# A change to a kernel

A Trainium2 kernel in raw Bass. Each change is traced through the code before it is run; then its result is given, and at the end why.

## The inputs

From the reference program:

~~~python
kernel_name = 'mk_seq_preln_d1_jaxref_r4_cf9b87'
~~~

The reference program's inputs, by name, type and shape:

~~~text
L0_attn_input_tensor: float32 [4, 1024, 256]
L0_attn_ln_gamma: float32 [256]
L0_attn_ln_beta: float32 [256]
L0_attn_W_in: float32 [256, 1160]
L0_attn_b_in: float32 [1160]
L0_attn_A_log: float32 [8]
L0_attn_D_skip: float32 [8]
L0_attn_dt_bias: float32 [8]
L0_attn_W_out: float32 [512, 256]
L0_attn_b_out: float32 [256]
L0_ffn_Wr: float32 [8, 256]
L0_ffn_br: float32 [8]
L0_ffn_Wl1: float32 [8, 256, 1024]
L0_ffn_bl1: float32 [8, 1024]
L0_ffn_Wl2: float32 [8, 512, 256]
L0_ffn_bl2: float32 [8, 256]
L0_ffn_biases_N: float32 [8]
~~~

## The kernel

This version passes the check below. Parts that the changes do not touch are left out, as marked.

~~~python
from contextlib import ExitStack
import concourse.bass as bass
from concourse import mybir
# ... lines 4 to 9 stand in the diff
AX_X = mybir.AxisListType.X
P = 128
D = 256
DK = D // P
INNER = 512
FB = INNER // P
HEADS = 8
HD = INNER // HEADS
STATE = 64
PROJ = 2 * INNER + 2 * STATE + HEADS
# ... lines 20 to 22 left out
CPS = SEQ // P
GC = 4
GT_ = GC * P
EPS = 1e-5
NE = 8
HID = 512
TOPK = 2
CHOICES = TOPK * CHUNKS
TILES = (TOPK * TOKENS + NE * (P - 1)) // P + 1
EB = 2 * HID + D
# ... lines 33 to 40 stand in the diff
    def did(self, ins):
        self.n += 1
        ins.then_inc(self.sem, 1)
        return self.n
    def wait(self, n=None):
        n = self.n if n is None else n
        self.eng.wait_ge(self.sem, self.per_round * self.r + (self.base + n) if self.per_round else self.base + n)
    def link(self, ins):
# ... lines 49 to 55 stand in the diff
            return c.enter_context(nc.sbuf_tensor(name, shape, dt))
        consts = {
            "ident": sb("ident", [P, P]), "le": sb("le", [P, P]), "gt": sb("gt", [P, P]),
# ... lines 59 to 68 stand in the diff
            "gather": sb("gather", [P, TPAD], U32), "scatter": sb("scatter", [P, TILES], U32),
# ... lines 70 to 80 stand in the diff
        return ctx.enter_context(nc.semaphore(name))
# ... lines 82 to 93 stand in the diff
    bouts = sb("bouts", [P, D])
    scratch, scratched = sb("scratch", [1, 2]), sem("scratched")
    xi, xr = sb("xi", [P, 2, GC, D]), sb("xr", [P, 2, GC, D])
    x1, u0 = sb("x1", [P, GC, D]), sb("u0", [P, GC, D])
# ... lines 98 to 113 stand in the diff
    st3, mv3, ve3, rs3 = sb("st3", [P, 6]), sb("mv3", [P, 2]), sb("ve3", [P, 1]), sb("rs3", [P, 1])
# ... lines 115 to 122 stand in the diff
    a_full, a_free, bd_ready, sp_ready, a_ready, sil_ready = (
        sem(n) for n in ("a_full", "a_free", "bd_ready", "sp_ready", "a_ready", "sil_ready"))
    segr_ready, seg_full, l_ready, g_full, gm_ready, m_ready = (
        sem(n) for n in ("segr_ready", "seg_full", "l_ready", "g_full", "gm_ready", "m_ready"))
    x_full, xs_ready, dtx_ready, wx_ready, dxs_ready = (
        sem(n) for n in ("x_full", "xs_ready", "dtx_ready", "wx_ready", "dxs_ready"))
    n_full, st_ready, yi_full, ye_full, y_ready, yt_full, gate_ready, o_full, xp_ready = (
        sem(n) for n in ("n_full", "st_ready", "yi_full", "ye_full", "y_ready", "yt_full", "gate_ready", "o_full",
                         "xp_ready"))
    stats3, rstd3, xf_ready, xft_full, xft_ready, sc_full, sc_ready = (
        sem(n) for n in ("stats3", "rstd3", "xf_ready", "xft_full", "xft_ready", "sc_full", "sc_ready"))
    dve_did, act_did, pool_did = sem("dve_did"), sem("act_did"), sem("pool_did")
    xg_dram = x.rearrange("(g c p) d -> g p c d", p=P, c=GC)
    zero_rows = out[TOKENS:TOKENS + P, :]
    NLOADS = 13
    def par(c):
        return c % 2
    def gpar(c):
        return (c // GC) % 2, c % GC
    def cnt(s, c):
        return s * CPS + (c + 1)
    def gcnt(s, g, per=1):
        return s * (2 * per) + per * (g + 1)
    block = ctx.enter_context(nc.Block())
    @block.sync
    def _(sp):
        def load_x(g_dram, half_):
            sp.dma_start(xi[:, half_], g_dram).then_inc(x_in[half_], 16)
# ... lines 151 to 166 stand in the diff
                    g = c // GC
                    sp.wait_ge(xr_ready, gcnt(s, g))
                    load_x(xg_dram[bass.ds(2 * s + (g + 2), 1)].rearrange("a p c d -> (a p) c d"), g)
                if 1 <= c <= CPS:
                    n = c - 1
                    sp.wait_ge(xp_ready, cnt(s, n))
                    sp.dma_start(out[bass.ds(s * SEQ + n * P, P), :], xp[:, par(n)]) \
                        .then_inc(xp_stored[par(n)], 16)
                    sp.wait_ge(xf_ready, cnt(s, n))
                    sp.dma_start(xf_dram[bass.ds(s * SEQ + n * P, P), :], xf[:, par(n)]) \
                        .then_inc(xf_stored[par(n)], 16)
        with sp.Fori(0, BATCH - 1) as s:
            body(s, False)
        body(BATCH - 1, True)
        for k in range(2):
# ... lines 182 to 188 stand in the diff
        pool.memset(wx[:, 0, 0:D], 0.0).then_inc(cleared, 1)
        for t, v in ((ident, 0.0), (le, 1.0), (gt, 1.0), (lt, 1.0), (ones, 1.0), (half, -0.5)):
            steps0.did(pool.memset(t[:], v))
        steps0.wait()
        for t, op, base, mult, step, fill in ((ident, ALU.not_equal, 0, 1, -1, 1.0), (le, ALU.is_ge, 0, -1, 1, 0.0),
                                              (gt, ALU.is_gt, 0, 1, -1, 0.0), (lt, ALU.is_gt, 0, -1, 1, 0.0)):
# ... lines 195 to 197 left out
        def rstd(dst, src, n, ready, value, done):
            pool.wait_ge(ready, value)
            pool.tensor_tensor(dst, src, half[:, 0:n], ALU.pow).then_inc(done, 1)
        def residual(s, g, steps, a, b):
            h = g % 2
            pool.wait_ge(x1_ready, gcnt(s, g))
            steps.link(pool.tensor_tensor(xr[:, h, a:b], xi[:, h, a:b], x1[:, a:b], ALU.add))
            ins = pool.tensor_tensor(xr[:, h, a:b], xr[:, h, a:b],
                                     bouts[:].unsqueeze(1).to_broadcast([P, b - a, D]), ALU.add)
            if b == GC:
                ins.then_inc(xr_ready, 1)
        def segment(s, n):
            h, k = gpar(n)
# ... lines 211 to 219 stand in the diff
            return t.unsqueeze(2).to_broadcast([P, HEADS, HD])
        def scaled(s, n):
            h, k = gpar(n)
            pool.wait_ge(xs_ready, cnt(s, n))
            pool.tensor_tensor(heads(dtx[:, par(n)]), heads(xs[:, par(n)]), per_head(dt[:, h, k]), ALU.mult) \
# ... lines 225 to 227 left out
            pool.wait_ge(a_free, gcnt(s, n // GC - 1, RING) + (GROUP_PRODUCTS.index("cum") + 3))
            pool.wait_ge(dtx_ready, cnt(s, n))
# ... lines 230 to 232 left out
        steps = Steps(pool, pool_did)
        rstd(rs1[:], ve1[:], GC, stats1, 1, rstd1)
        pool.wait_ge(c_load, 16 * NLOADS)
# ... lines 236 to 238 left out
        pool.wait_ge(c_const, 16)
        scaled(0, 0)
        def body(s, nxt):
            steps = Steps(pool, pool_did, base=1, per_round=POOL_LINKS, r=s)
            for c in range(CPS + 1):
                ahead = c < CPS - 1 or (nxt and c == CPS - 1)
                g = c // GC + 1
# ... lines 246 to 258 stand in the diff
        with pool.Fori(0, BATCH - 1) as s:
            body(s, True)
        body(BATCH - 1, False)
    @block.scalar
    def _(act):
        act.sem_inc(a_free, 2)
        act.sem_inc(xft_ready, 1)
        act.sem_inc(sc_ready, 1)
        for k in range(2):
            act.sem_inc(xp_stored[k], 16)
            act.sem_inc(xf_stored[k], 16)
        act.wait_ge(c_load, 16 * NLOADS)
# ... lines 271 to 276 stand in the diff
                if what not in parts:
                    continue
                src = pa[k % 2]
                if what != "bd":
# ... lines 281 to 287 stand in the diff
                    act.activation(spa[:], bd[:, h, :, STATE:], ACT.Abs).then_inc(act_did, 1)
                    act.activation(spr[:], bd[:, h, :, STATE:], ACT.Relu).then_inc(a_free, 1)
                    act.wait_ge(act_did, gcnt(s, g - 1, 2) + 2)
# ... lines 291 to 299 stand in the diff
                        .then_inc(a_free, 1)
                else:
                    f = int(what[1])
                    act.wait_ge(sil_ready, gcnt(s, g - 1, FB) + (f + 1))
                    act.activation(zh[:, f % 2], src[:], ACT.Identity, bias=bzh[:, f:f + 1], scale=0.5)
                    act.activation(th[:, f % 2], src[:], ACT.Tanh, bias=bzh[:, f:f + 1], scale=0.5) \
                        .then_inc(a_free, 1)
        def decay(s, n):
            act.wait_ge(seg_full, cnt(s, n))
# ... lines 309 to 314 stand in the diff
                .then_inc(xft_ready, 1)
            act.wait_ge(sc_full, cnt(s, n))
            act.activation(scores[:, bass.ds(s * CPS + n, 1)], ps[1][:, 0:NE].unsqueeze(1), ACT.Identity) \
                .then_inc(sc_ready, 1)
        group(0, 0, GROUP_PRODUCTS)
# ... lines 320 to 332 stand in the diff
            body(s, True)
        body(BATCH - 1, False)
    @block.vector
    def _(dve):
# ... lines 337 to 339 left out
        dve.wait_ge(nega_ready, 1)
        dve.wait_ge(masks, 10)
# ... lines 342 to 349 left out
        def normalise(dst, src, mv, rs, done):
            for k in range(GC):
                ins = dve.tensor_scalar(dst[:, k], src[:, k], mv[:, k, 0:1], rs[:, k:k + 1], ALU.subtract, ALU.mult)
            ins.then_inc(done, 1)
# ... lines 354 to 356 left out
        def first_norm(s, g, steps):
            dve.wait_ge(rstd1, gcnt(s, g))
            if not (isinstance(s, int) and 2 * s + g == 0):
                dve.wait_ge(xr_ready, gcnt(s, g - 1))
            normalise(x1, xi[:, g % 2], mv1, rs1, x1_ready)
            dve.wait_ge(x1_ready, gcnt(s, g))
            stats(x1, ve2, mv2, steps, stats2)
        def second_norm(s, g):
            dve.wait_ge(rstd2, gcnt(s, g))
# ... lines 366 to 377 stand in the diff
            dve.tensor_tensor(bd[:, g % 2], pa[0][:, 0:n].rearrange("p (c n) -> p c n", c=GC),
                              bdts[:].unsqueeze(1).to_broadcast([P, GC, STATE + HEADS]), ALU.add).then_inc(bd_ready, 1)
        def silu(s, g):
            for f in range(FB):
                dve.wait_ge(a_free, gcnt(s, g - 1, RING) + (GROUP_PRODUCTS.index(f"z{f}") + 3))
                dve.scalar_tensor_tensor(sil[:, g % 2, f], th[:, f % 2], 1.0, zh[:, f % 2], ALU.add, ALU.mult) \
                    .then_inc(sil_ready, 1)
# ... lines 385 to 393 stand in the diff
                              gm[:, par(n)].unsqueeze(1).to_broadcast([P, HEADS, P]), ALU.mult).then_inc(m_ready, 1)
        def state(s, n, steps):
            h, k = gpar(n)
            dve.wait_ge(n_full, s * (CPS - 1) + (n + 1))
            if n == 0:
                dve.tensor_copy(hst[:, 1], pg[0:STATE, :]).then_inc(st_ready, 1)
# ... lines 400 to 402 left out
            steps.link(dve.tensor_tensor(new.rearrange("p (h d) -> p h d", h=HEADS),
                                         hst[:, par(n)].rearrange("p (h d) -> p h d", h=HEADS),
                                         ex[0:STATE, h, 2, k].unsqueeze(2).to_broadcast([STATE, HEADS, HD]), ALU.mult))
            dve.tensor_tensor(new, new, pg[0:STATE, :], ALU.add).then_inc(st_ready, 1)
        def gate(s, n):
# ... lines 408 to 415 stand in the diff
            dve.wait_ge(o_full, cnt(s, n))
            dve.wait_ge(xp_stored[par(n)], s * (8 * CPS) + 16 * (n // 2 + 1))
            dve.tensor_tensor(xp[:, par(n)], po[:, 0:D], xr[:, h, k], ALU.add).then_inc(xp_ready, 1)
            dve.wait_ge(xp_ready, cnt(s, n))
            a = steps.did(dve.bn_stats(st3[:], xp[:, par(n)]))
# ... lines 421 to 424 left out
        def last_norm(s, n):
            dve.wait_ge(rstd3, cnt(s, n))
            dve.wait_ge(xf_stored[par(n)], s * (8 * CPS) + 16 * (n // 2 + 1))
            dve.tensor_scalar(xf[:, par(n)], xp[:, par(n)], mv3[:, 0:1], rs3[:], ALU.subtract, ALU.mult) \
                .then_inc(xf_ready, 1)
        def output(s, n, steps):
            h, k = gpar(n)
            dve.wait_ge(yi_full, cnt(s, n))
            dve.wait_ge(dxs_ready, cnt(s, n))
            yy = y[:, par(n)]
            if n:
                dve.wait_ge(ye_full, s * (CPS - 1) + n)
                steps.link(dve.tensor_tensor(yy.rearrange("p (h d) -> p h d", h=HEADS),
                                             po[:].rearrange("p (h d) -> p h d", h=HEADS),
                                             ex[:, h, 0, k].unsqueeze(2).to_broadcast([P, HEADS, HD]), ALU.mult))
                steps.link(dve.tensor_tensor(yy, py[:], yy, ALU.add))
                dve.tensor_tensor(yy, yy, dxs[:, par(n)], ALU.add).then_inc(y_ready, 1)
# ... lines 442 to 456 stand in the diff
            steps = Steps(dve, dve_did, base=base, per_round=per_round, r=s)
            for c in range(CPS):
# ... lines 459 to 525 stand in the diff
                    for j, m in enumerate((le, gt, ones)):
                        ins = pe.matmul(dst[:, j * n:(j + 1) * n], m[:], aa[:, h].rearrange("p c n -> p (c n)"),
                                        start=True, stop=True)
# ... lines 529 to 562 stand in the diff
            pe.wait_ge(gm_ready, cnt(s, n))
            pe.matmul(pg[0:STATE, :], bd[:, h, k, 0:STATE], wx[:, par(n)], start=True, stop=True).then_inc(n_full, 1)
        def transposed(s, n):
            pe.wait_ge(y_ready, cnt(s, n))
            for f in range(FB):
                ins = pe.transpose(py[:, f * P:(f + 1) * P], y[:, par(n), f * P:(f + 1) * P], ident[:])
            ins.then_inc(yt_full, 1)
# ... lines 570 to 577 stand in the diff
            pe.wait_ge(dtx_ready, cnt(s, n))
            for hh in range(HEADS):
                ins = pe.matmul(py[:, hh * HD:(hh + 1) * HD], lm[:, par(n), hh], dtx[:, par(n), hh * HD:(hh + 1) * HD],
                                start=True, stop=True)
            ins.then_inc(yi_full, 1)
        def across(s, n):
            h, k = gpar(n)
            pe.wait_ge(st_ready, s * (CPS - 1) + n)
            pe.wait_ge(xp_ready, cnt(s, n - 1))
            pe.matmul(po[:], ct[:, h, k * P:(k + 1) * P], hst[:, par(n)], start=True, stop=True).then_inc(ye_full, 1)
        def turn_xf(s, n, exps):
            pe.wait_ge(xf_ready, cnt(s, n))
            pe.wait_ge(l_ready, cnt(s, exps))
            pe.wait_ge(sc_ready, s * CPS + (n + 1))
            for d in range(DK):
                ins = pe.transpose(ps[0][:, d * P:(d + 1) * P], xf[:, par(n), d * P:(d + 1) * P], ident[:])
            ins.then_inc(xft_full, 1)
        def router(s, n):
            pe.wait_ge(xft_ready, s * CPS + (n + 2))
            for d in range(DK):
                ins = pe.matmul(ps[1][:, 0:NE], xft[:, par(n), d], wrs[:, d], start=d == 0, stop=d == DK - 1)
            ins.then_inc(sc_full, 1)
# ... lines 600 to 602 left out
        def body(s, nxt):
            for c in range(CPS):
                ahead = c < CPS - 1 or nxt
# ... lines 606 to 609 left out
                if ahead:
                    inner_x(s, c + 1)
                    scores_cb(s, c + 1)
                if c:
                    out_proj(s, c - 1)
# ... lines 615 to 625 stand in the diff
            out_proj(s, CPS - 1)
            turn_xf(s, CPS - 2, CPS if nxt else CPS - 1)
            router(s, CPS - 2)
            turn_xf(s, CPS - 1, CPS if nxt else CPS - 1)
            router(s, CPS - 1)
# ... lines 631 to 638 stand in the diff
        return ctx.enter_context(nc.semaphore(name))
    lt, ones = consts["lt"], consts["ones"]
    te = [P, CHUNKS, NE]
# ... lines 642 to 650 left out
    before = [sb("before0", te), sb("before1", te)]
# ... lines 652 to 663 left out
    hot_r = sb("hot_r", [P, RINGS, P])
    named = sb("named", [P, 2, TILES])
    empty, dest = sb("empty", [P, TILES]), sb("dest", [P, TILES])
# ... lines 667 to 674 stand in the diff
    @block.sync
    def _(sp):
# ... lines 677 to 689 stand in the diff
                                        (iota_r[:], [[1, P]], 0, 0), (iota_t[:], [[1, TILES]], 0, 0),
                                        (token1[:], [[0, TOPK], [P, CHUNKS]], 1, 1), (spare[:], [[0, 1]], TOKENS + 1, 1)):
            pool.iota(t, pattern=pattern, base=start, channel_multiplier=mult,
                      allow_small_or_imprecise_dtypes=True).then_inc(iotas, 1)
        pool.memset(tab["gather"][:, TILES:], 0)
        pool.memset(tab["expert"][:, TILES:], 0).then_inc(iotas, 1)
        pool.wait_ge(iotas, 7)
        pool.wait_ge(tf_ready, 1)
        pool.tensor_tensor(hot_t[:, :, 0], hot_t[:, :, 0],
                           token1[:].rearrange("p k c -> p (k c)").unsqueeze(2).to_broadcast([P, CHOICES, TILES]),
                           ALU.mult).then_inc(id_ready, 1)
    @block.scalar
    def _(act):
        act.wait_ge(e_in, 1)
        act.activation(wts[:], wts[:], ACT.Exp).then_inc(e_out, 1)
    @block.vector
    def _(dve):
        steps = Steps(dve, did)
# ... lines 708 to 712 left out
        dve.wait_ge(b_in, 16)
# ... lines 714 to 717 left out
        dve.tensor_copy(eb3[:, 2], eb_rest[:]).then_inc(b_out, 1)
        dve.wait_ge(rows_in, 32)
        do(dve.tensor_tensor(scores[:], scores[:], per_expert(brs), ALU.add))
        do(dve.tensor_reduce(top[:], scores[:], AX_X, ALU.max))
        dve.tensor_tensor(wts[:], scores[:], per_chunk(top[:]), ALU.subtract).then_inc(e_in, 1)
        do(dve.tensor_tensor(biased[:], scores[:], per_expert(bns), ALU.add))
        dve.wait_ge(iotas, 7)
# ... lines 725 to 732 left out
        dve.tensor_tensor(chosen[:], pick[:, 0], pick[:, 1], ALU.add).then_inc(chosen_ready, 1)
        dve.wait_ge(e_out, 1)
# ... lines 735 to 743 left out
        dve.wait_ge(counted, 1)
        do(dve.tensor_copy(before[0][:], pt[:, 0:CHUNKS * NE].rearrange("p (c e) -> p c e", e=NE)))
        src, far = 0, 1
        while far < CHUNKS:
# ... lines 748 to 750 left out
            src, far = 1 - src, 2 * far
# ... lines 752 to 779 left out
        dve.tensor_tensor(hot_t[:, :, 1], hot_t[:, :, 0],
                          val[:].rearrange("p k c -> p (k c)").unsqueeze(2).to_broadcast([P, CHOICES, TILES]),
                          ALU.mult).then_inc(tf_ready, 1)
# ... lines 783 to 799 left out
    def _(pe):
        flat = chosen[:].rearrange("p c e -> p (c e)")
        pe.wait_ge(chosen_ready, 1)
        pe.matmul(pr[:, 0:CHUNKS * NE], lt[:], flat, start=True, stop=True)
        pe.matmul(pt[:, 0:CHUNKS * NE], ones[:], flat, start=True, stop=True).then_inc(counted, 1)
# ... lines 805 to 810 left out
def experts(nc, ctx, consts, tab, w1s, w2s, b3, xf_dram, out):
    def sb(name, shape, dt=F32):
        return ctx.enter_context(nc.sbuf_tensor(name, shape, dt))
    def sem(name):
        return ctx.enter_context(nc.semaphore(name))
    def bank(name):
        return ctx.enter_context(nc.psum_tensor(name, [P, 512], F32))
# ... lines 818 to 831 left out
        sem(n) for n in ("start", "ig_ready", "gathered_", "xt_full", "xt_ready", "e_a_full", "h_full", "tanh_ready", "hh_ready",
                         "ht_full", "ht_ready", "y_full", "wt_ready", "yw_ready", "is_ready", "ones_ready",
                         "sg_ready"))
# ... lines 835 to 871 left out
    def _(act):
# ... lines 873 to 876 left out
        def tanh(i, j):
            act.wait_ge(a_full, UNROLL * i + (j + 1))
            act.activation(tg[:, j % 2], pa_[j % 2][:], ACT.Tanh, scale=0.5).then_inc(tanh_ready, 1)
        def ht_copy(i, j):
            act.wait_ge(ht_full, UNROLL * i + (j + 1))
            act.activation(ht[:, j % 2].rearrange("p f t -> p (f t)"), pht[:], ACT.Identity).then_inc(ht_ready, 1)
# ... lines 883 to 896 left out
    def _(dve):
        dve.memset(ones3[:], 1.0).then_inc(ones_ready, 1)
        def swiglu(i, j):
            b = j % 2
            dve.wait_ge(tanh_ready, UNROLL * i + (j + 1))
            dve.scalar_tensor_tensor(sg[:, b], tg[:, b], 1.0, pa_[b][:], ALU.add, ALU.mult).then_inc(sg_ready, 1)
            dve.wait_ge(sg_ready, UNROLL * i + (j + 1))
            dve.wait_ge(h_full, UNROLL * i + (j + 1))
            dve.scalar_tensor_tensor(hh[:, b], sg[:, b], 0.5, pb_[b][:], ALU.mult, ALU.mult).then_inc(hh_ready, 1)
        def weigh(i, j):
            b = j % 2
            dve.tensor_copy(wt[:, b:b + 1], tab["weight"][:, bass.ds(UNROLL * i + j, 1)]).then_inc(wt_ready, 1)
# ... lines 909 to 912 left out
            dve.tensor_scalar(yw[:, b], pyy[:, 0:D], wt[:, b:b + 1], None, ALU.mult).then_inc(yw_ready, 1)
# ... lines 914 to 924 left out
    def _(pe):
        pe.sem_inc(xt_full, 1)
        pe.wait_ge(ones_ready, 1)
        def transpose_x(i, j, guard=True):
# ... lines 929 to 932 left out
            for d in range(DK):
                ins = pe.transpose(pxt[:, d * P:(d + 1) * P], xg[:, k, d * P:(d + 1) * P], ident[:])
            ins.then_inc(xt_full, 1)
        def expert(i, j):
            return pe.value_load(tab["expert"][0:1, bass.ds(UNROLL * i + j, 1)], min_val=0, max_val=NE - 1)
        def up(i, j, half, guard=True):
# ... lines 939 to 943 left out
            dst = (pa_[b], pb_[b])[half]
            pe.matmul(dst[:], ones3[:], b3[:, bass.ds(e * EB + half * HID, HID)], start=True, stop=False)
            for d in range(DK):
                ins = pe.matmul(dst[:], xt[:, b, d],
                                w1s[:, bass.ds(e, 1), d, half * HID:(half + 1) * HID]
                                .rearrange("p a n -> p (a n)"), start=False, stop=d == DK - 1)
            ins.then_inc((a_full, h_full)[half], 1)
        def transpose_h(i, j):
# ... lines 952 to 955 left out
            for f in range(FB):
                ins = pe.transpose(pht[:, f * P:(f + 1) * P], hh[:, b, f * P:(f + 1) * P], ident[:])
            ins.then_inc(ht_full, 1)
        def down(i, j):
# ... lines 960 to 965 left out
            for f in range(FB):
                ins = pe.matmul(pyy[:, 0:D], ht[:, b, f], w2s[:, bass.ds(e, 1), f].rearrange("p a n -> p (a n)"),
                                start=False, stop=f == FB - 1)
            ins.then_inc(y_full, 1)
# ... lines 970 to 988 left out
def kernel(**inputs):
# ... lines 990 to 996 left out
    b_in, w_in = arr("attn_b_in"), arr("attn_W_in")
    n_b = 2 * INNER
    w_in = np.concatenate([w_in[:, :n_b], w_in[:, n_b + STATE:n_b + 2 * STATE], w_in[:, n_b:n_b + STATE],
                           w_in[:, n_b + 2 * STATE:]], axis=1)
    laid = {
        "x": arr("attn_input_tensor").reshape(TOKENS, D),
# ... lines 1003 to 1009 stand in the diff
        "dtb": arr("attn_dt_bias").reshape(1, HEADS), "bout": arr("attn_b_out").reshape(1, D),
        "wr": blocks(arr("ffn_Wr").T), "br": arr("ffn_br").reshape(1, NE), "bn": arr("ffn_biases_N").reshape(1, NE),
        "w1": arr("ffn_Wl1").reshape(NE, DK, P, 2 * HID).transpose(2, 0, 1, 3),
        "w2": arr("ffn_Wl2").reshape(NE, FB, P, D).transpose(2, 0, 1, 3),
        "eb": np.concatenate([arr("ffn_bl1"), arr("ffn_bl2")], axis=1).reshape(P, NE * EB // P),
# ... lines 1015 to 1020 left out
    build(nc, out=out, **aps)
    r = run_bass_kernel_spmd(nc, [{"in_" + k: v for k, v in laid.items()}], core_ids=[0])
    return r.results[0]["out_rows"][:TOKENS].reshape(BATCH, SEQ, D)
~~~

## The check

Each version is built for the chip and then run in the instruction-level simulator with its race detector on. The run must end, and the outputs must be finite and agree with the reference within bounds. A version can fail by a data race, a semaphore race, a deadlock, NaN or inf, wrong values, a read of memory that it has not written, or a refusal by the build. The simulator fills memory that was never written with NaN and refuses most reads of bytes that still belong to an earlier tile.

## Change 1, to the kernel above

~~~diff
--- before.py
+++ after.py
@@ -4,6 +4,7 @@
 ALU = mybir.AluOpType
 ACT = mybir.ActivationFunctionType
 F32 = mybir.dt.float32
+F32R = mybir.dt.float32r
 BF16 = mybir.dt.bfloat16
 I32 = mybir.dt.int32
 U32 = mybir.dt.uint32
@@ -33,8 +34,8 @@
 UNROLL = 4
 AHEAD = 3
 TPAD = TILES + AHEAD + 1
-RING = 10
-GROUP_PRODUCTS = ["u0", "u1", "bd", "bt", "ct", "cum", "z0", "z1", "z2", "z3"]
+GROUP_PRODUCTS = ["u0", "u1", "bd", "cb", "cum", "z0", "z1", "z2", "z3"]
+RING = len(GROUP_PRODUCTS)
 class Steps:
     def __init__(self, eng, sem, base=0, per_round=0, r=0):
         self.eng, self.sem, self.base, self.per_round, self.r, self.n = eng, sem, base, per_round, r, 0
@@ -49,7 +50,11 @@
         self.wait(self.did(ins))
 def wait_here(eng, scratch):
     eng.tensor_tensor(scratch[:, 0:1], scratch[:, 1:2], scratch[:, 1:2], ALU.add)
-def build(nc, x, win, wout, gam, bet, bz, bbc, bx, bdt, alog, dskip, dtb, bout, wr, br, bn, w1, w2, eb, out):
+def split_matmul(pe, dst, lhs, rhs, start, stop):
+    pe.matmul(dst, lhs[1], rhs[0], start=start, stop=False)
+    pe.matmul(dst, lhs[0], rhs[1], start=False, stop=False)
+    return pe.matmul(dst, lhs[0], rhs[0], start=False, stop=stop)
+def build(nc, x, win, wout, gam, bet, bz, bcb, bx, bdt, alog, dskip, dtb, bout, wr, br, bn, w1, w2, eb, out):
     xf_dram = nc.dram_tensor("xf_dram", (TOKENS, D), F32, kind="Internal").ap()
     with ExitStack() as ctx:
         def sb(name, shape, dt=F32, c=ctx):
@@ -59,10 +64,10 @@
             "lt": sb("lt", [P, P]), "ones": sb("ones", [P, P]), "half": sb("half", [P, 8]),
         }
         scores = sb("scores", [P, CHUNKS, NE])
+        with ExitStack() as c:
+            mamba(nc, c, consts, scores, xf_dram, x, win, wout, gam, bet, bz, bcb, bx, bdt, alog, dskip, dtb,
+                  bout, wr, out)
         w1s = sb("w1s", [P, NE, DK, 2 * HID])
-        with ExitStack() as c:
-            mamba(nc, c, consts, scores, w1s, xf_dram, x, win, wout, gam, bet, bz, bbc, bx, bdt, alog, dskip, dtb,
-                  bout, wr, w1, out)
         w2s = sb("w2s", [P, NE, FB, D])
         b3 = sb("b3", [3, NE * EB], BF16)
         tab = {
@@ -70,11 +75,11 @@
             "weight": sb("weight", [P, TILES]), "expert": sb("expert", [1, TPAD], I32),
         }
         with ExitStack() as c:
-            route(nc, c, consts, scores, tab, w2s, b3, w2, eb, br, bn)
+            route(nc, c, consts, scores, tab, w1s, w2s, b3, w1, w2, eb, br, bn)
         with ExitStack() as c:
             experts(nc, c, consts, tab, w1s, w2s, b3, xf_dram, out)
-def mamba(nc, ctx, consts, scores, w1s, xf_dram, x, win, wout, gam, bet, bz, bbc, bx, bdt, alog, dskip, dtb, bout,
-          wr, w1, out):
+def mamba(nc, ctx, consts, scores, xf_dram, x, win, wout, gam, bet, bz, bcb, bx, bdt, alog, dskip, dtb, bout,
+          wr, out):
     def sb(name, shape, dt=F32):
         return ctx.enter_context(nc.sbuf_tensor(name, shape, dt))
     def sem(name):
@@ -82,12 +87,13 @@
     def bank(name):
         return ctx.enter_context(nc.psum_tensor(name, [P, 512], F32))
     ident, le, gt, lt, ones, half = (consts[k] for k in ("ident", "le", "gt", "lt", "ones", "half"))
-    wins = sb("wins", [P, DK, PROJ])
-    wouts = sb("wouts", [P, FB, D])
+    winp = [sb(f"win_{n}", [P, DK, PROJ], F32R) for n in ("high", "low")]
+    woutp = [sb(f"wout_{n}", [P, FB, D], F32R) for n in ("high", "low")]
+    gtr = sb("gtr", [P, P], F32R)
     wrs = sb("wrs", [P, DK, NE])
     gams, bets = sb("gams", [P, DK]), sb("bets", [P, DK])
     bzs, bzh = sb("bzs", [P, FB]), sb("bzh", [P, FB])
-    bbcs = sb("bbcs", [STATE, 2])
+    bcbs = sb("bcbs", [2 * STATE, 1])
     bxs = sb("bxs", [P, INNER])
     bdts, dtbs = sb("bdts", [P, STATE + HEADS]), sb("dtbs", [P, HEADS])
     alogs, nega, dsk = sb("alogs", [P, HEADS]), sb("nega", [P, HEADS]), sb("dsk", [P, HEADS])
@@ -98,16 +104,21 @@
     st = sb("st", [P, GC, 6])
     mv1, mv2 = sb("mv1", [P, GC, 2]), sb("mv2", [P, GC, 2])
     ve1, ve2, rs1, rs2 = (sb(n, [P, GC]) for n in ("ve1", "ve2", "rs1", "rs2"))
-    ut = sb("ut", [P, 2, DK, GT_])
+    ut = sb("ut", [P, DK, GT_])
+    utp = [sb(f"ut_{n}", [P, 2, DK, GT_], F32R) for n in ("high", "low")]
     zh, th = sb("zh", [P, 2, GT_]), sb("th", [P, 2, GT_])
     sil = sb("sil", [P, 2, FB, GT_])
     bt, ct = sb("bt", [STATE, 2, GT_]), sb("ct", [STATE, 2, GT_])
     bd = sb("bd", [P, 2, GC, STATE + HEADS])
     spa, spe, spl, spr = (sb(n, [P, GC, HEADS]) for n in ("spa", "spe", "spl", "spr"))
     dt, aa = sb("dt", [P, 2, GC, HEADS]), sb("aa", [P, 2, GC, HEADS])
+    aap = [sb(f"aa_{n}", [P, 2, GC, HEADS], F32R) for n in ("high", "low")]
     ex = sb("ex", [P, 2, 3, GC, HEADS])
-    xs, dtx, wx, dxs, y, gT = (sb(n, [P, 2, INNER]) for n in ("xs", "dtx", "wx", "dxs", "y", "gT"))
-    segr, lm = sb("segr", [P, 2, HEADS, P]), sb("lm", [P, 2, HEADS, P])
+    xs, dtx, wx, dxs, y = (sb(n, [P, 2, INNER]) for n in ("xs", "dtx", "wx", "dxs", "y"))
+    gT = sb("gT", [P, INNER])
+    gTp = [sb(f"gT_{n}", [P, 2, INNER], F32R) for n in ("high", "low")]
+    segr = [sb(f"segr_{n}", [P, HEADS, P], F32R) for n in ("high", "low")]
+    lm = sb("lm", [P, 2, HEADS, P])
     gm = sb("gm", [P, 2, P])
     hst = sb("hst", [STATE, 2, INNER])
     xp, xf, xft = sb("xp", [P, 2, D]), sb("xf", [P, 2, D]), sb("xft", [P, 2, DK, P])
@@ -115,8 +126,14 @@
     pa = [bank("pa0"), bank("pa1")]
     ps = [bank("ps0"), bank("ps1")]
     px, pg, py, po = bank("px"), bank("pg"), bank("py"), bank("po")
-    c_const, c_load, c_w1, masks = sem("c_const"), sem("c_load"), sem("c_w1"), sem("masks")
-    cleared, nega_ready = sem("cleared"), sem("nega_ready")
+    raw = sil[:].rearrange("p a f t -> p (a f t)")
+    win_raw = raw[:, 0:DK * PROJ].rearrange("p (d n) -> p d n", d=DK)
+    wout_raw = raw[:, DK * PROJ:DK * PROJ + FB * D].rearrange("p (f n) -> p f n", f=FB)
+    c_const, c_load, masks = sem("c_const"), sem("c_load"), sem("masks")
+    cleared, nega_ready, high_ready, parts_ready = (
+        sem(n) for n in ("cleared", "nega_ready", "high_ready", "parts_ready"))
+    ut_ready, uh_ready, ul_ready, ah_ready, gt_ready, gh_ready = (
+        sem(n) for n in ("ut_ready", "uh_ready", "ul_ready", "ah_ready", "gt_ready", "gh_ready"))
     x_in, xp_stored, xf_stored = ([sem(f"{n}{k}") for k in range(2)] for n in ("x_in", "xp_stored", "xf_stored"))
     stats1, rstd1, x1_ready, xr_ready, stats2, rstd2, u0_ready = (
         sem(n) for n in ("stats1", "rstd1", "x1_ready", "xr_ready", "stats2", "rstd2", "u0_ready"))
@@ -151,16 +168,14 @@
         def row(a):
             return a.partition_broadcast(P)
         load_x(xg_dram[0], 0)
-        for dst, src in ((gams[:], gam), (bets[:], bet), (wins[:, :, 0:PROJ], win), (bzs[:], bz), (bbcs[:], bbc),
+        for dst, src in ((gams[:], gam), (bets[:], bet), (win_raw, win), (bzs[:], bz), (bcbs[:], bcb),
                          (bdts[:], row(bdt[0])), (dtbs[:], row(dtb[0])), (bxs[:], row(bx[0])),
                          (alogs[:], row(alog[0])), (dsk[:], row(dskip[0])), (bouts[:], row(bout[0])),
-                         (wrs[:], wr), (wouts[:], wout)):
+                         (wrs[:], wr), (wout_raw, wout)):
             sp.dma_start(dst, src).then_inc(c_load, 16)
         load_x(xg_dram[1], 1)
         sp.wait_ge(cleared, 1)
         sp.dma_start(zero_rows, wx[:, 0, 0:D]).then_inc(c_const, 16)
-        for e in range(NE):
-            sp.dma_start(w1s[:, e], w1[:, e]).then_inc(c_w1, 16)
         def body(s, last):
             for c in range(CPS + 2):
                 if c % GC == 0 and c < CPS and not last:
@@ -182,7 +197,6 @@
             sp.wait_ge(xp_stored[k], 16 * (CHUNKS // 2 + 1))
             sp.wait_ge(xf_stored[k], 16 * (CHUNKS // 2 + 1))
         sp.wait_ge(c_const, 16)
-        sp.wait_ge(c_w1, 16 * NE)
     @block.gpsimd
     def _(pool):
         steps0 = Steps(pool, masks)
@@ -211,9 +225,11 @@
             pool.wait_ge(a_ready, gcnt(s, n // GC))
             if n:
                 pool.wait_ge(seg_full, cnt(s, n - 1))
-            pool.tensor_tensor(segr[:, par(n)], le[:].unsqueeze(1).to_broadcast([P, HEADS, P]),
-                               aa[:, h, k].unsqueeze(2).to_broadcast([P, HEADS, P]), ALU.mult) \
-                .then_inc(segr_ready, 1)
+            for part in range(2):
+                ins = pool.tensor_tensor(segr[part][:], le[:].unsqueeze(1).to_broadcast([P, HEADS, P]),
+                                         aap[part][:, h, k].bitcast(F32).unsqueeze(2).to_broadcast([P, HEADS, P]),
+                                         ALU.mult)
+            ins.then_inc(segr_ready, 1)
         def heads(t):
             return t.rearrange("p (h d) -> p h d", h=HEADS)
         def per_head(t):
@@ -246,13 +262,14 @@
                 prepares = c < CPS and (g == 1 or nxt)
                 if ahead:
                     segment(s, c + 1)
+                if prepares and c % GC == 1:
+                    rstd(rs2[:], ve2[:], GC, stats2, gcnt(s, g), rstd2)
+                if ahead:
                     scaled(s, c + 1)
                 if prepares and c % GC == 0:
                     rstd(rs1[:], ve1[:], GC, stats1, gcnt(s, g), rstd1)
                 if c:
                     rstd(rs3[:], ve3[:], 1, stats3, cnt(s, c - 1), rstd3)
-                if prepares and c % GC == 0:
-                    rstd(rs2[:], ve2[:], GC, stats2, gcnt(s, g), rstd2)
                 if prepares and c % GC in (1, 2):
                     a = 2 * (c % GC - 1)
                     residual(s, g, steps, a, a + 2)
@@ -271,6 +288,10 @@
         act.mul(bzh[:], bzs[:], 0.5).then_inc(act_did, 1)
         act.activation(nega[:], alogs[:], ACT.Exp).then_inc(nega_ready, 1)
         act.wait_ge(act_did, 1)
+        act.activation(winp[0][:], win_raw, ACT.Identity).then_inc(high_ready, 1)
+        act.activation(woutp[0][:], wout_raw, ACT.Identity).then_inc(high_ready, 1)
+        act.wait_ge(masks, 10)
+        act.activation(gtr[:], gt[:], ACT.Identity).then_inc(high_ready, 1)
         def group(s, g, parts):
             h = g % 2
             for k, what in enumerate(GROUP_PRODUCTS):
@@ -281,7 +302,9 @@
                     act.wait_ge(a_full, gcnt(s, g - 1, RING) + (k + 1))
                 if what in ("u0", "u1"):
                     d = int(what[1])
-                    act.activation(ut[:, h, d], src[:], ACT.Identity, bias=bets[:, d:d + 1],
+                    act.activation(ut[:, d], src[:], ACT.Identity, bias=bets[:, d:d + 1],
+                                   scale=gams[:, d:d + 1])
+                    act.activation(utp[0][:, h, d], src[:], ACT.Identity, bias=bets[:, d:d + 1],
                                    scale=gams[:, d:d + 1]).then_inc(a_free, 1)
                 elif what == "bd":
                     act.wait_ge(bd_ready, gcnt(s, g))
@@ -291,9 +314,9 @@
                     act.activation(spe[:], spa[:], ACT.Exp, scale=-1.0).then_inc(act_did, 1)
                     act.wait_ge(act_did, gcnt(s, g - 1, 2) + 3)
                     act.activation(spl[:], spe[:], ACT.Ln, bias=1.0).then_inc(sp_ready, 1)
-                elif what in ("bt", "ct"):
-                    j = int(what == "ct")
-                    act.activation((bt, ct)[j][:, h], src[0:STATE, :], ACT.Identity, bias=bbcs[:, j:j + 1]) \
+                elif what == "cb":
+                    act.activation(ct[:, h], src[0:STATE, :], ACT.Identity, bias=bcbs[0:STATE])
+                    act.activation(bt[:, h], src[STATE:2 * STATE, :], ACT.Identity, bias=bcbs[STATE:2 * STATE]) \
                         .then_inc(a_free, 1)
                 elif what == "cum":
                     act.activation(ex[:, h].rearrange("p a c n -> p (a c n)"), src[:, 0:3 * GC * HEADS], ACT.Exp) \
@@ -309,6 +332,9 @@
             act.activation(lm[:, par(n), 0:4], ps[0][:].rearrange("p (h i) -> p h i", h=4), ACT.Exp)
             act.activation(lm[:, par(n), 4:8], ps[1][:].rearrange("p (h i) -> p h i", h=4), ACT.Exp) \
                 .then_inc(l_ready, 1)
+        def gate_high(s, n):
+            act.wait_ge(gt_ready, cnt(s, n))
+            act.activation(gTp[0][:, par(n)], gT[:], ACT.Identity).then_inc(gh_ready, 1)
         def router(s, n):
             act.wait_ge(xft_full, cnt(s, n))
             act.activation(xft[:, par(n)].rearrange("p d t -> p (d t)"), ps[0][:, 0:D], ACT.Identity) \
@@ -320,13 +346,18 @@
         decay(0, 0)
         def body(s, nxt):
             for c in range(CPS):
+                g, k = c // GC + 1, c % GC
+                if c:
+                    gate_high(s, c - 1)
                 if c < CPS - 1 or nxt:
                     decay(s, c + 1)
+                if k == 1 and (g == 1 or nxt):
+                    group(s, g, ["u0", "u1"])
                 if c >= 2:
                     router(s, c - 2)
-                g, k = c // GC + 1, c % GC
                 if g == 1 or nxt:
                     group(s, g, STAGES[k])
+            gate_high(s, CPS - 1)
             router(s, CPS - 2)
             router(s, CPS - 1)
         with act.Fori(0, BATCH - 1) as s:
@@ -366,12 +397,19 @@
             if not (isinstance(s, int) and 2 * s + g == 0):
                 dve.wait_ge(a_full, gcnt(s, g - 2, RING) + 2)
             normalise(u0, x1, mv2, rs2, u0_ready)
+        def low_u(s, g):
+            for d in range(DK):
+                dve.wait_ge(a_free, gcnt(s, g - 1, RING) + (d + 3))
+                dve.tensor_tensor(utp[1][:, g % 2, d], ut[:, d], utp[0][:, g % 2, d].bitcast(F32), ALU.subtract) \
+                    .then_inc(ul_ready, 1)
         def steps_dt(s, g, steps):
             h = g % 2
             dve.wait_ge(sp_ready, gcnt(s, g))
             steps.link(dve.tensor_tensor(dt[:, h], spr[:], spl[:], ALU.add))
-            dve.scalar_tensor_tensor(aa[:, h], dt[:, h], -1.0, nega[:].unsqueeze(1).to_broadcast([P, GC, HEADS]),
-                                     ALU.mult, ALU.mult).then_inc(a_ready, 1)
+            steps.link(dve.scalar_tensor_tensor(aa[:, h], dt[:, h], -1.0,
+                                                nega[:].unsqueeze(1).to_broadcast([P, GC, HEADS]), ALU.mult, ALU.mult))
+            steps.link(dve.tensor_copy(aap[0][:, h], aa[:, h]))
+            dve.tensor_tensor(aap[1][:, h], aa[:, h], aap[0][:, h].bitcast(F32), ALU.subtract).then_inc(a_ready, 1)
         def by_token(s, g):
             n = GC * (STATE + HEADS)
             dve.wait_ge(a_full, gcnt(s, g - 1, RING) + (GROUP_PRODUCTS.index("bd") + 1))
@@ -385,9 +423,10 @@
         def inner_x(s, n):
             dve.wait_ge(x_full, cnt(s, n))
             dve.tensor_tensor(xs[:, par(n)], px[:], bxs[:], ALU.add).then_inc(xs_ready, 1)
-        def mixing(s, n):
+        def masked(s, n):
             dve.wait_ge(g_full, cnt(s, n))
             dve.tensor_tensor(gm[:, par(n)], pg[:, 0:P], le[:], ALU.mult).then_inc(gm_ready, 1)
+        def mixing(s, n):
             dve.wait_ge(gm_ready, cnt(s, n))
             dve.wait_ge(l_ready, cnt(s, n))
             dve.tensor_tensor(lm[:, par(n)], lm[:, par(n)],
@@ -408,8 +447,13 @@
             h, k = gpar(n)
             dve.wait_ge(yt_full, cnt(s, n))
             dve.wait_ge(sil_ready, gcnt(s, n // GC, FB) + 2)
-            dve.tensor_tensor(gT[:, par(n)].rearrange("p (f t) -> p f t", f=FB),
+            dve.tensor_tensor(gT[:].rearrange("p (f t) -> p f t", f=FB),
                               py[:].rearrange("p (f t) -> p f t", f=FB), sil[:, h, :, k * P:(k + 1) * P], ALU.mult) \
+                .then_inc(gt_ready, 1)
+        def gate_low(s, n):
+            dve.wait_ge(gh_ready, cnt(s, n))
+            dve.wait_ge(gt_ready, cnt(s, n))
+            dve.tensor_tensor(gTp[1][:, par(n)], gT[:], gTp[0][:, par(n)].bitcast(F32), ALU.subtract) \
                 .then_inc(gate_ready, 1)
         def residual(s, n, steps):
             h, k = gpar(n)
@@ -442,15 +486,20 @@
             else:
                 dve.tensor_tensor(yy, py[:], dxs[:, par(n)], ALU.add).then_inc(y_ready, 1)
         steps = Steps(dve, dve_did)
+        dve.wait_ge(high_ready, 2)
+        dve.tensor_tensor(winp[1][:], win_raw, winp[0][:].bitcast(F32), ALU.subtract).then_inc(parts_ready, 1)
+        dve.tensor_tensor(woutp[1][:], wout_raw, woutp[0][:].bitcast(F32), ALU.subtract).then_inc(parts_ready, 1)
         first_stats(0, 0, steps)
         first_norm(0, 0, steps)
         second_norm(0, 0)
-        dve.wait_ge(c_load, 16 * NLOADS)
+        low_u(0, 0)
+        dve.wait_ge(parts_ready, 2)
         steps.link(dve.tensor_tensor(bdts[:, STATE:], bdts[:, STATE:], dtbs[:], ALU.add))
         by_token(0, 0)
         steps_dt(0, 0, steps)
         silu(0, 0)
         inner_x(0, 0)
+        masked(0, 0)
         mixing(0, 0)
         base = steps.n
         def body(s, nxt, per_round):
@@ -459,67 +508,74 @@
                 ahead = c < CPS - 1 or nxt
                 g, k = c // GC + 1, c % GC
                 prepares = g == 1 or nxt
+                if c:
+                    gate(s, c - 1)
                 if c < CPS - 1:
                     state(s, c, steps)
                 if c:
-                    gate(s, c - 1)
+                    gate_low(s, c - 1)
                 if prepares and k == 1:
                     second_norm(s, g)
                 if ahead:
                     inner_x(s, c + 1)
+                    masked(s, c + 1)
                 if prepares and k == 0:
                     first_stats(s, g, steps)
                 if prepares and k == 2:
                     steps_dt(s, g, steps)
                 if c:
                     residual(s, c - 1, steps)
+                if prepares and k == 1:
+                    low_u(s, g)
                 output(s, c, steps)
                 if c:
                     last_norm(s, c - 1)
+                if ahead:
+                    mixing(s, c + 1)
                 if prepares and k == 0:
                     first_norm(s, g, steps)
-                if ahead:
-                    mixing(s, c + 1)
                 if prepares and k == 1:
                     by_token(s, g)
                 if prepares and k == 3:
                     silu(s, g)
             gate(s, CPS - 1)
+            gate_low(s, CPS - 1)
             residual(s, CPS - 1, steps)
             last_norm(s, CPS - 1)
             return steps.n
-        DVE_STEPS = 2 * (4 * GC + 1) + (CPS - 2) + 2 * CPS + 2 * (CPS - 1)
+        DVE_STEPS = 2 * (4 * GC + 3) + (CPS - 2) + 2 * CPS + 2 * (CPS - 1)
         with dve.Fori(0, BATCH - 1) as s:
             assert body(s, True, DVE_STEPS) == DVE_STEPS
         body(BATCH - 1, False, DVE_STEPS)
     @block.tensor
     def _(pe):
         pe.wait_ge(masks, 10)
-        pe.wait_ge(c_load, 16 * NLOADS)
+        pe.wait_ge(high_ready, 3)
+        pe.wait_ge(parts_ready, 2)
         def group(s, g, parts):
             h = g % 2
             for k, what in enumerate(GROUP_PRODUCTS):
                 if what not in parts:
                     continue
                 dst = pa[k % 2]
-                pe.wait_ge(a_free, gcnt(s, g - 1, RING) + (k + 1))
+                pe.wait_ge(a_free, gcnt(s, g - 1, RING) + max(k + 1, 2))
                 if what in ("u0", "u1"):
                     d = int(what[1])
                     pe.wait_ge(u0_ready, gcnt(s, g))
                     for c in range(GC):
                         ins = pe.transpose(dst[:, c * P:(c + 1) * P], u0[:, c, d * P:(d + 1) * P], ident[:])
                 elif what == "bd":
-                    pe.wait_ge(a_free, gcnt(s, g - 1, RING) + 4)
+                    pe.wait_ge(ul_ready, gcnt(s, g, 2))
                     n0 = STATE + HEADS
                     for c in range(GC):
                         for d in range(DK):
-                            ins = pe.matmul(dst[:, c * n0:(c + 1) * n0], ut[:, h, d, c * P:(c + 1) * P],
-                                            wins[:, d, PROJ - n0:PROJ], start=d == 0, stop=d == DK - 1)
-                elif what in ("bt", "ct"):
-                    j = 2 * INNER + STATE * int(what == "bt")
+                            ins = split_matmul(pe, dst[:, c * n0:(c + 1) * n0],
+                                               [u[:, h, d, c * P:(c + 1) * P] for u in utp],
+                                               [w[:, d, PROJ - n0:PROJ] for w in winp], d == 0, d == DK - 1)
+                elif what == "cb":
                     for d in range(DK):
-                        ins = pe.matmul(dst[0:STATE, :], wins[:, d, j:j + STATE], ut[:, h, d], start=d == 0,
-                                        stop=d == DK - 1)
+                        ins = split_matmul(pe, dst[:], [w[:, d, 2 * INNER:2 * INNER + 2 * STATE] for w in winp],
+                                           [u[:, h, d] for u in utp], d == 0, d == DK - 1)
                 elif what == "cum":
                     pe.wait_ge(a_ready, gcnt(s, g))
                     n = GC * HEADS
@@ -529,34 +585,36 @@
                 else:
                     f = int(what[1])
                     for d in range(DK):
-                        ins = pe.matmul(dst[:], wins[:, d, f * P:(f + 1) * P], ut[:, h, d], start=d == 0,
-                                        stop=d == DK - 1)
+                        ins = split_matmul(pe, dst[:], [w[:, d, f * P:(f + 1) * P] for w in winp],
+                                           [u[:, h, d] for u in utp], d == 0, d == DK - 1)
                 ins.then_inc(a_full, 1)
         def inner_x(s, n):
             h, k = gpar(n)
             if n:
                 pe.wait_ge(xs_ready, cnt(s, n - 1))
             for d in range(DK):
-                ins = pe.matmul(px[:], ut[:, h, d, k * P:(k + 1) * P], wins[:, d, INNER:2 * INNER], start=d == 0,
-                                stop=d == DK - 1)
+                ins = split_matmul(pe, px[:], [u[:, h, d, k * P:(k + 1) * P] for u in utp],
+                                   [w[:, d, INNER:2 * INNER] for w in winp], d == 0, d == DK - 1)
             ins.then_inc(x_full, 1)
         def scores_cb(s, n):
             h, k = gpar(n)
-            pe.wait_ge(a_free, gcnt(s, n // GC - 1, RING) + (GROUP_PRODUCTS.index("ct") + 3))
+            pe.wait_ge(segr_ready, cnt(s, n))
+            if n:
+                pe.wait_ge(l_ready, cnt(s, n - 1))
+                pe.wait_ge(xft_ready, s * CPS + (max(n - 3, 0) + 1))
+                pe.wait_ge(sc_ready, s * CPS + (max(n - 3, 0) + 1))
+            for j in range(2):
+                for part in (1, 0):
+                    ins = pe.matmul(ps[j][:], gtr[:], segr[part][:, 4 * j:4 * j + 4].rearrange("p h i -> p (h i)"),
+                                    start=part == 1, stop=part == 0)
+            ins.then_inc(seg_full, 1)
+            pe.wait_ge(a_free, gcnt(s, n // GC - 1, RING) + (GROUP_PRODUCTS.index("cb") + 3))
             if n == CPS:
                 pe.wait_ge(gm_ready, cnt(s, n - 1))
             elif n:
                 pe.wait_ge(st_ready, s * (CPS - 1) + n)
             pe.matmul(pg[:, 0:P], bt[:, h, k * P:(k + 1) * P], ct[:, h, k * P:(k + 1) * P], start=True, stop=True) \
                 .then_inc(g_full, 1)
-            pe.wait_ge(segr_ready, cnt(s, n))
-            if n:
-                pe.wait_ge(xft_ready, s * CPS + (max(n - 3, 0) + 1))
-                pe.wait_ge(sc_ready, s * CPS + (max(n - 3, 0) + 1))
-            for j in range(2):
-                ins = pe.matmul(ps[j][:], gt[:], segr[:, par(n), 4 * j:4 * j + 4].rearrange("p h i -> p (h i)"),
-                                start=True, stop=True)
-            ins.then_inc(seg_full, 1)
         def new_state(s, n):
             h, k = gpar(n)
             pe.wait_ge(wx_ready, cnt(s, n))
@@ -570,8 +628,8 @@
         def out_proj(s, n):
             pe.wait_ge(gate_ready, cnt(s, n))
             for f in range(FB):
-                ins = pe.matmul(po[:, 0:D], gT[:, par(n), f * P:(f + 1) * P], wouts[:, f], start=f == 0,
-                                stop=f == FB - 1)
+                ins = split_matmul(pe, po[:, 0:D], [g[:, par(n), f * P:(f + 1) * P] for g in gTp],
+                                   [w[:, f] for w in woutp], f == 0, f == FB - 1)
             ins.then_inc(o_full, 1)
         def within(s, n):
             pe.wait_ge(m_ready, cnt(s, n))
@@ -615,11 +673,13 @@
                 if c >= 2:
                     turn_xf(s, c - 2, c + 1 if ahead else c)
                 within(s, c)
+                g, k = c // GC + 1, c % GC
+                if k == 1 and (g == 1 or nxt):
+                    group(s, g, ["u0", "u1"])
                 if c:
                     across(s, c)
                 if c >= 2:
                     router(s, c - 2)
-                g, k = c // GC + 1, c % GC
                 if g == 1 or nxt:
                     group(s, g, STAGES[k])
             transposed(s, CPS - 1)
@@ -631,8 +691,8 @@
         with pe.Fori(0, BATCH - 1) as s:
             body(s, True)
         body(BATCH - 1, False)
-STAGES = [[], ["u0", "u1", "bd"], ["bt", "ct", "cum"], ["z0", "z1", "z2", "z3"]]
-def route(nc, ctx, consts, scores, tab, w2s, b3, w2, eb, br, bn):
+STAGES = [[], ["bd"], ["cb", "cum"], ["z0", "z1", "z2", "z3"]]
+def route(nc, ctx, consts, scores, tab, w1s, w2s, b3, w1, w2, eb, br, bn):
     def sb(name, shape, dt=F32):
         return ctx.enter_context(nc.sbuf_tensor(name, shape, dt))
     def sem(name):
@@ -667,8 +727,8 @@
     ex_t, ex_f = sb("ex_t", [1, TILES, NE]), sb("ex_f", [1, TILES])
     pr = ctx.enter_context(nc.psum_tensor("pr", [P, 512], F32))
     pt = ctx.enter_context(nc.psum_tensor("pt", [P, 512], F32))
-    rows_in, loaded, w2_in, b_in, b_out, iotas, e_in, e_out, chosen_ready, counted = (
-        sem(n) for n in ("rows_in", "r_loaded", "w2_in", "b_in", "b_out", "iotas", "e_in", "e_out", "chosen_ready", "counted"))
+    rows_in, loaded, w_in, b_in, b_out, iotas, e_in, e_out, chosen_ready, counted = (
+        sem(n) for n in ("rows_in", "r_loaded", "w_in", "b_in", "b_out", "iotas", "e_in", "e_out", "chosen_ready", "counted"))
     onehot, tabled, did, w_ready, id_ready, tf_ready = (
         sem(n) for n in ("onehot", "tabled", "route_did", "w_ready", "id_ready", "tf_ready"))
     block = ctx.enter_context(nc.Block())
@@ -677,13 +737,14 @@
         sp.dma_start(brs[:], br[0].partition_broadcast(P)).then_inc(rows_in, 16)
         sp.dma_start(bns[:], bn[0].partition_broadcast(P)).then_inc(rows_in, 16)
         sp.dma_start(ebs[:], eb).then_inc(b_in, 16)
+        for e in range(NE):
+            sp.dma_start(w1s[:, e], w1[:, e]).then_inc(w_in, 16)
+            sp.dma_start(w2s[:, e], w2[:, e]).then_inc(w_in, 16)
         sp.wait_ge(b_out, 1)
         for k in range(3):
             sp.dma_start(b3[k:k + 1, :], eb3[:, k]).then_inc(loaded, 16)
-        for e in range(NE):
-            sp.dma_start(w2s[:, e], w2[:, e]).then_inc(w2_in, 16)
         sp.wait_ge(loaded, 16 * 3)
-        sp.wait_ge(w2_in, 16 * NE)
+        sp.wait_ge(w_in, 16 * 2 * NE)
     @block.gpsimd
     def _(pool):
         for t, pattern, start, mult in ((order[:], [[-1, NE]], NE, 0), (iota_k[:], [[P, CHUNKS]], 0, 0),
@@ -1003,7 +1064,7 @@
         "win": blocks(w_in), "wout": blocks(arr("attn_W_out")),
         "gam": arr("attn_ln_gamma").reshape(DK, P).T, "bet": arr("attn_ln_beta").reshape(DK, P).T,
         "bz": b_in[:INNER].reshape(FB, P).T,
-        "bbc": b_in[n_b:n_b + 2 * STATE].reshape(2, STATE).T,
+        "bcb": np.concatenate([b_in[n_b + STATE:n_b + 2 * STATE], b_in[n_b:n_b + STATE]]).reshape(2 * STATE, 1),
         "bx": b_in[INNER:n_b].reshape(1, INNER),
         "bdt": np.concatenate([b_in[n_b:n_b + STATE], b_in[PROJ - HEADS:]]).reshape(1, -1),
         "alog": arr("attn_A_log").reshape(1, HEADS), "dskip": arr("attn_D_skip").reshape(1, HEADS),
~~~

### Trace

1. Hunks in order.
 - F32R is added; GROUP_PRODUCTS goes from 10 to 9 entries ("bt" and "ct" merge into "cb") and RING becomes 9.
 - `split_matmul` issues three products.
 - `w1s` is allocated after mamba and loaded in route.
 - wins, wouts, ut, gT, segr and part of aa become high/low pairs. `ut`, `gT` and each `segr` part have one buffer. Raw weights lie over `sil`.
 - New semaphores: high_ready, parts_ready, ut/uh/ul/ah_ready, gt/gh_ready. c_w1 goes.
 - gpsimd: two segr products; rs2 moves to c%GC==1.
 - scalar: high parts, "cb", gate_high, early u0/u1.
 - vector: low_u, gate_low, masked split from mixing, new order, new DVE_STEPS.
 - tensor: split products, reordered scores_cb, early u0/u1.
 - Host: bcb replaces bbc.

2. Does the raw overlay fit? `raw` has 2*4*512 = 4096 floats. win_raw takes 2*1160 = 2320 and wout_raw 4*256 = 1024, total 3344. Scalar reads it after `act.wait_ge(c_load, 16 * NLOADS)`, and the load list still has 13 entries. Vector reads it after `dve.wait_ge(high_ready, 2)`. The first overwrite is silu(0,0), behind `parts_ready` 2 on the same engine. The overlay is safe, and the removed c_load waits of vector and tensor are implied through high_ready.

3. Space: growth is win 9280, wout 4096, gtr 512, ut 12288, aap 512 and gT 6144 bytes, about 32 KiB. The 64 KiB of `w1s` leaves the mamba phase. Route already held it.

4. The ring is odd now; which bank does each product use? u0 pa0, u1 pa1, bd pa0, cb pa1, cum pa0, z0 pa1, z1 pa0, z2 pa1, z3 pa0. The next u0 takes pa0 directly after z3. With an initial a_free of 2, waiting for 9g+1 would free only z2. `max(k + 1, 2)` asks for 9g+2, so z3 of the prior group is freed. u1 also waits 9g+2; bd waits 9g+3, u0 freed; z3 (k=8) waits 9g+9, z1 freed. Other offsets: z0 has index 5, +3 = 8 = 2+6, its own release. cb: 3+3 = 6 = 2+4. cum: 4+3 = 7 = 2+5. The numbers hold, and by_token reads pa[0], bd's bank.

5. Single `ut`: can scalar overwrite group g before low_u(g) has read it? low_u increments ul_ready twice, and bd on tensor waits `gcnt(s, g, 2)` = 4s+2(g+1). Scalar's next u0 waits for a later a_full of tensor, so it follows. low_u itself waits 9g+d+3, which is 2+9g+(d+1): the release sits on the second activation, behind the `ut` write on a strict FIFO. utp[h] from group g-2 was last read by inner_x, earlier on tensor than the a_full waited for.

6. Steps: steps_dt now makes three links where it made one. DVE_STEPS goes from 4*GC+1 to 4*GC+3 per group, matching. aap[0] is linked before aap[1] reads it; a_ready comes last, after aa and both parts.

7. segr has one buffer. Pool waits `seg_full, cnt(s, n - 1)`, which the final of four matmuls raises. n=0 is the prologue only, and n=CPS carries the next sequence. Both pool writes precede segr_ready on the second one; each Q7 core handles its own partitions and completion joins all eight.

8. ps banks: scores_cb(n) now writes them before pg. Readers are decay(n-1), covered by the added `l_ready, cnt(s, n - 1)`, and the router copies. For n=5, both waits ask for 8s+3 = initial 1 + routers 0 and 1. Tensor iteration c=4 has issued router(1) in iteration 3, and it is the latest. For n=1 the value is 8s+1, all earlier routers. turn_xf keeps its own l_ready wait. The lm slot of n-2 was read by within(n-2), ahead of seg_full(n) on tensor.

9. pg: for n from 1 to CPS-1 the g product waits `st_ready` s*(CPS-1)+n, state(n-1) done; masked(n) raises gm_ready and new_state waits it. Mixing later reads gm[par(n)], not overwritten until masked(n+2), whose g_full wait follows tensor's wait for m_ready in within(n).

10. Gate chain, iteration c=1: vector gate(0) waits yt_full and writes gT; scalar gate_high(0) waits gt_ready; gate_low(0) waits gh_ready and raises gate_ready; out_proj(0) follows. Next gT write, gate(1), stands behind gate_low(0), which already waited for scalar's read. gTp[par(n)] from n-2 was read by out_proj(n-2), before transposed(n). within(c) overwrites py after out_proj(c-1) has waited gate_ready, hence after gate's read.

11. Deadlock, c=1 (k=1). Pool: segment(2) needs seg_full(1), from tensor iteration 0; then rs2 needs stats2, from first_norm at the end of vector iteration 0. Vector: gate(0), state(1), gate_low(0), second_norm(rs2), inner_x(2), masked(2), residual(0), low_u, output(1). Tensor: inner_x, scores_cb(2), out_proj(0), within(1), u0/u1 (u0_ready), across(1) (xp_ready 0, from residual). Scalar: gate_high(0), decay(2), u0/u1, then bd. low_u needs scalar's copies, which need tensor's transposes, which need second_norm: all earlier. output waits ye_full, after them. mixing(2) waits decay(2), already behind scores_cb(2). Lines 606 to 609 are left out; st_ready of scores_cb(c+1) requires new_state(c) there, as the passing order also required. No cycle appears.

12. Had pool's rs2 followed scaled(c+1), it would wait for inner_x(c+1), which stands behind second_norm: a cycle. The placement before `scaled` avoids that. At k=0, rs1 waits first_stats, before first_norm; mixing(c+1) in between needs only decay. At k=3, z2 on scalar waits sil_ready from silu at vector's iteration end, with no dependence back. Last chunk: gate, gate_high(7), gate_low, out_proj, residual follow one another.

13. Operands: F32R tensors meet only F32R in matmuls, while cum and the transposes stay float32. Producers write the F32R type; arithmetic reads use bitcast(F32). cb outputs 128 partitions; scalar reads partitions 64 to 127 with the bias at the same start and writes partition 0, a quadrant start. The Trainium skill does not name a scalar rule against that. Columns: w_in is reordered C then B at 2*INNER, and bcb is C then B, matching ct from 0:64 and bt from 64:128. bd takes the last 72 columns, B and dt.

14. Accumulation: in bd each 72-column slice sets start at its first product, clearing the bank's bits but not data; the six products end before the next slice starts. seg starts on part 1 and stops on part 0.

15. Values: dropping low*low leaves an error near float32 rounding, and gtr holds exact ones and zeros. A close top-2 choice in the router could flip, yet the error resembles that of reordered float32.

16. Route: w_in gets 16 loads, waited as 16*2*NE = 256, and b_out is raised independently. w1s overlays mamba's memory after its block ends, like w2s.

17. No fault was found. The riskiest new access is u0 into pa0 after z3, closed by `max(k + 1, 2)`; next is the single `ut`, closed by the ul_ready wait. Remaining doubt is a builder rule on float32r and the reduced precision. The forecast is a pass.

Verdict before the run: it passes the check (chance of passing: 82 in 100).

### Result

The version passed the check.

## Why change 1 passed

A near version failed with a data race:

~~~text
PsumBankConflict: PSUM bank conflict (core 0): PE WRITE(ps0) and the earlier Activation READ(ps0) both use PSUM bank 2, partitions 0-31, and nothing orders them: the earlier instruction is Activation instruction #25 and engine PE is only synchronized with Activation instructions through #24.
Prior Instruction I-590 : ACT Activation wait:S[seg_full]>=1 out=[dt.float32@lm_set:[[2048, 128], [1, 512]]] in=[dt.float32@ps0_set:[[512, 128], [1, 512]], 0, 1, 0] func=ActivationFunctionType.Exp 
[cut]
~~~

From that version to this one:

~~~diff
--- before.py
+++ after.py
@@ -601,4 +601,5 @@
             pe.wait_ge(segr_ready, cnt(s, n))
             if n:
+                pe.wait_ge(l_ready, cnt(s, n - 1))
                 pe.wait_ge(xft_ready, s * CPS + (max(n - 3, 0) + 1))
                 pe.wait_ge(sc_ready, s * CPS + (max(n - 3, 0) + 1))
~~~

The easiest place to break was the reordered `scores_cb`. Its `ps` matmuls used to follow the `pg` product. For n below `CPS`, that product's `st_ready` wait protected `ps0` and `ps1` indirectly: `state(n-1)` sits on the vector queue behind `mixing(n-1)`, which had waited `l_ready`. The `ps` matmuls now come before that wait, so for n = 1 of the first sequence and for n = 2 the order rests on `pe.wait_ge(l_ready, cnt(s, n - 1))`; from n = 4 on, the `l_ready` wait of `turn_xf` in the tensor iteration before asks for the same count. `decay` raises `l_ready` on its second Exp, after both bank reads.

The near version differs by that line alone. Its message names a PE write of `ps0` against an Activation read with `wait:S[seg_full]>=1`, output `lm` and Exp. That fits the first activation of `decay(0, 0)`; the write is likely the first `ps[0]` matmul of `scores_cb(s, 1)`. For n = 1 the `xft_ready` and `sc_ready` waits ask only for 1, which the initial `sem_inc` supplies, so neither orders PE after that read. PE was synchronized only through Activation #24, and the read is #25.

The PSUM page states the rule: two engines on one bank and quadrant at once collide, and the chip does not arbitrate. The message applies it to bank 2, partitions 0-31.

The trace in hindsight. The forecast was right. Step 8 decided it: it names `decay(n-1)` as a reader of the `ps` banks and closes it with the added `l_ready` wait, the very line whose absence made the near version race. 

Step 17 ranked `pa0` and the single `ut` as riskier; no run shows either failing. Step 11 leaned on left-out lines for where `new_state` stands. Steps 13 and 15 rested on assumed builder and float32r behaviour. For this version the pass settles the doubts about deadlock, the build accepting the float32r operands, and precision within the check's bounds. It does not settle them for the chip.

To carry over. When a PSUM write is moved ahead of another product in the same routine, check whether the wait it used to follow also ordered it, through another engine's queue, after the bank's last reader. If so, a wait that covers that reader, directly or through a later instruction or another engine, must now stand before the write.
